# A change to a kernel

A Trainium2 kernel in raw Bass. Each change is traced through the code before it is run; then its result is given, and at the end why.

## The inputs

From the reference program:

~~~python
kernel_name = 'mk_macaron_d2_jaxref_r8_f95d7f'
~~~

The reference program's inputs, by name, type and shape:

~~~text
L0_attn_x: float32 [32, 256, 128]
L0_attn_Wq: float32 [128, 128]
L0_attn_bq: float32 [128]
L0_attn_Wd: float32 [128, 32]
L0_attn_bd: float32 [32]
L0_attn_Wu: float32 [32, 256]
L0_attn_bu: float32 [256]
L0_attn_Wo: float32 [128, 128]
L0_attn_bo: float32 [128]
L0_ffn_weight: float32 [128, 128]
L0_ffn_aux_weight1: float32 [128, 128]
L0_ffn_aux_weight2: float32 [128, 128]
L0_ffn_bias: float32 [128]
L1_attn_Q: float32 [64, 128, 16]
L1_attn_K: float32 [64, 128, 16]
L1_attn_V: float32 [64, 128, 16]
L1_attn_W: float32 [128, 64, 16]
L1_ffn_w_freq_real: float32 [128, 128]
L1_ffn_w_freq_imag: float32 [128, 128]
L1_ffn_bias: float32 [128]
~~~

## The kernel

This version passes the check below. Parts that the changes do not touch are left out, as marked.

~~~python
import concourse.bass as bass
import numpy as np
from concourse import mybir
from contextlib import ExitStack
F32 = mybir.dt.float32
F32R = mybir.dt.float32r
BF16 = mybir.dt.bfloat16
ALU = mybir.AluOpType
ACT = mybir.ActivationFunctionType
AX = mybir.AxisListType
B, T, D = 32, 256, 128
P = 128
TILES = B * T // P
BT = T // P
G = 16
GT = TILES // G
GB = B // G
GW = GT * D
H0, R = 16, 32
E0 = D // H0
H, DQ, DV = 16, 64, 64
PAIRS = H // 2
EPS = 1e-5
Z_EPS = 1e-6
MASKED = -3.0e38
SCORE_SCALE = 1.0 / D
OUT_SCALE = 1.0 / H
LEAD = 3
class Count:
    def __init__(self, i, step=1, base=0):
        self.i, self.step, self.base = i, step, base
# ... lines 32 to 38 left out
    __rmul__ = __mul__
def count(n):
    return n.i * n.step + n.base if isinstance(n, Count) else n
def groups(eng, stages):
    def turn(t):
        for lead, f in stages:
            if 0 <= t + lead < G:
                f(t + lead, (t + lead) % 2)
    for t in range(-LEAD, 2):
        turn(t)
    last = (G - LEAD) // 2
    with eng.Fori(1, last) as i:
        for j in range(2):
            for lead, f in stages:
                f(Count(i, 2, j + lead), (j + lead) % 2)
    for t in range(2 * last, G):
        turn(t)
def batches(eng, batch):
    batch(0, 0, first=True)
    batch(1, 1)
    with eng.Fori(1, B // 2 - 1) as i:
        for j in range(2):
            batch(Count(i, 2, j), j)
    batch(B - 2, 0)
    batch(B - 1, 1, last=True)
def above_0(n):
    return isinstance(n, Count) or n > 0
def build(nc, x, Wq, bq, Wd, bd, Wu, bu, Wo, bo, W1, W2, W3, ffn_bias, Q, K, V, W, w_re, w_im, fft_bias, dft, out):
    ctx = ExitStack()
    with ctx:
        def sb(name, shape, dt=F32):
            return ctx.enter_context(nc.sbuf_tensor(name, shape, dt))
        def sem(name):
            return ctx.enter_context(nc.semaphore(name))
        x_all = sb("x_all", [P, TILES * D])
        ident = sb("ident", [P, P])
        mask = sb("mask", [P, T])
        ones_bf = sb("ones_bf", [P, 512], BF16)
        head_mask = sb("head_mask", [P, 4, P])
        wq_s = sb("wq_s", [P, D]); wd_s = sb("wd_s", [P, R]); wu_s = sb("wu_s", [R, 2 * D])
        bd_s = sb("bd_s", [R, 1]); wo_s = sb("wo_s", [P, D])
        w123_s = sb("w123_s", [P, 3, D]); wre_s = sb("wre_s", [P, D]); wim_s = sb("wim_s", [P, D])
        dft_s = sb("dft_s", [P, 3, D])
        rows = sb("rows", [1, 4 * D + 2 * D])
        BQ, BFFN, BFFT, BO, BU = 0, D, 2 * D, 3 * D, 4 * D
# ... lines 84 to 92 left out
        biasq_bf = sb("biasq_bf", [P, P], BF16)
        FFN_B, FFT_B, BO_B, KV_B = range(4)
# ... lines 95 to 99 left out
        wz = sb("wz", [P, PAIRS, D])
        half_neg = sb("half_neg", [P, GT]); eps_t = sb("eps_t", [P, GT])
        bst = sb("bst", [P, 2, GT, 6]); mv = sb("mv", [P, 2, GT, 2])
        veps = sb("veps", [P, 2, GT]); rstd = sb("rstd", [P, 2, GT])
        pause = sb("pause", [P, 5])
        xn = sb("xn", [P, 2, GW])
        xT = sb("xT", [P, 2, GW])
        th = sb("th", [P, 2, GW])
        eq = sb("eq", [P, GW]); ek = sb("ek", [P, GT, P])
        phq = sb("phq", [P, 2, GW]); phk = sb("phk", [P, GT, P])
        vones = sb("vones", [P, GT, 2 * P])
        cbd = sb("cbd", [P, GB, 2 * P])
        zr = sb("zr", [P, GW]); yT0 = sb("yT0", [P, GW])
        x_hi = sb("x_hi", [P, 2, T], F32R); x_lo = sb("x_lo", [P, 2, T], F32R)
        u_hi = sb("u_hi", [P, 2, 2, T], F32R); u_lo = sb("u_lo", [P, 2, 2, T], F32R)
        neg_max = sb("neg_max", [P, 2, 4]); rsum = sb("rsum", [P, 2, 4]); rinv = sb("rinv", [P, 2, 4])
# ... lines 116 to 119 left out
        ps = ctx.enter_context(nc.psum_tensor("ps", [P, 8, 512], F32))
        in_first = sem("in_first"); in_rest = sem("in_rest")
        in_small = sem("in_small"); in_qk = sem("in_qk"); in_vw = sem("in_vw")
        pool_const = sem("pool_const");
        su_pe = sem("su_pe"); su_ev = sem("su_ev"); su_row = sem("su_row"); su_x = sem("su_x")
        su_hi = sem("su_hi"); su_lo = sem("su_lo"); w_heads_ready = sem("w_heads_ready")
        stats_done = sem("stats_done"); mv_ready = sem("mv_ready")
        pool_step = sem("pool_step"); rstd_ready = sem("rstd_ready")
        xn_ready = sem("xn_ready"); tr_done = sem("tr_done"); xT_ready = sem("xT_ready")
        mm_done = sem("mm_done"); th_ready = sem("th_ready"); x_ready = sem("x_ready")
        q_done = sem("q_done"); kv_done = sem("kv_done"); ek_ready = sem("ek_ready"); eq_ready = sem("eq_ready"); v0_ready = sem("v0_ready"); phi_ready = sem("phi_ready")
        ctx_done = sem("ctx_done"); cbd_ready = sem("cbd_ready"); nd_done = sem("nd_done")
        den_ready = sem("den_ready"); zr_ready = sem("zr_ready"); y0_ready = sem("y0_ready")
        u_done = sem("u_done"); uhi_ready = sem("uhi_ready"); ulo_ready = sem("ulo_ready")
        s_done = sem("s_done"); max_ready = sem("max_ready"); exp_ready = sem("exp_ready")
        rinv_ready = sem("rinv_ready"); pn_ready = sem("pn_ready"); pt_done = sem("pt_done")
# ... lines 136 to 141 left out
        SMALL_LOADS = 16
        def xg(g, t=0, n=GT):
            return x_all[:, bass.ds(count(g * GW + t * D), n * D)]
        def xb(b, t=0, n=BT):
            return x_all[:, bass.ds(count(b * (BT * D) + t * D), n * D)]
        LIN_Q, LIN_KV, LIN_C, LIN_N, LIN_D, LIN_O = 1, 2, 4, 5, 6, 7
        kv = ps[:, LIN_KV:LIN_KV + 2, :].rearrange("p b (t n) -> p (b t) n", n=2 * P)
        BANK_OUT = 2
        BANK_U, BANK_S, BANK_X, BANK_T = 0, 1, 5, 6
        y_bank = ps[:, BANK_T + 1, 512 - T:512]
        FFN1, LIN, FFN2, SPEC1, SPEC2 = range(5)
        X_BEFORE = {FFN1: 0, LIN: G, FFN2: 2 * G, SPEC1: 3 * G, SPEC2: 4 * G + B}
        X_SOFT = 4 * G
        LN_SOFT = 4 * G
        def ln_no(phase, g):
            return g + (phase * G if phase < SPEC2 else LN_SOFT + B)
        V_TURN = 4
        @block.sync
        def _(sp):
            def tiles_of(a, b0, b1):
                return a[b0:b1].rearrange("b (t p) d -> p (b t) d", p=P)
            sp.dma_start(x_all[:, 0:2 * GW].rearrange("p (t d) -> p t d", d=D), tiles_of(x, 0, 2 * GB)).then_inc(in_first, 16)
            sp.dma_start(x_all[:, 2 * GW:].rearrange("p (t d) -> p t d", d=D), tiles_of(x, 2 * GB, B)).then_inc(in_rest, 16)
            sp.dma_start(q_raw, Q.rearrange("q d h -> q (d h)")).then_inc(in_qk, 16)
            sp.dma_start(k_raw, K.rearrange("q d h -> q (d h)")).then_inc(in_qk, 16)
            sp.dma_start(v_raw, V.rearrange("q d h -> q (d h)")).then_inc(in_vw, 16)
            sp.dma_start(w_raw, W.rearrange("d v h -> d (v h)")).then_inc(in_vw, 16)
            with sp.Fori(0, G) as i:
                g = Count(i)
                sp.wait_ge(x_ready, count(g + (X_BEFORE[SPEC2] + 1)))
                sp.dma_start(out[bass.ds(count(g * GB), GB)].rearrange("b (t p) d -> p (b t) d", p=P),
                             xg(g).rearrange("p (t d) -> p t d", d=D)).then_inc(out_done, 16)
            sp.wait_ge(out_done, 16 * G)
        @block.gpsimd
        def _(pool):
            nc.gpsimd.memset(ident[:], 0.0).then_inc(pool_step, 1)
            nc.gpsimd.memset(mask[:], 0.0).then_inc(pool_step, 1)
            nc.gpsimd.memset(head_mask[:], 1.0).then_inc(pool_step, 1)
            nc.gpsimd.memset(half_neg[:], -0.5)
            nc.gpsimd.memset(eps_t[:], EPS)
            nc.gpsimd.memset(ones_bf[:], 1.0)
            nc.gpsimd.memset(vones[:], 1.0)
            pool.wait_ge(pool_step, 3)
            nc.gpsimd.affine_select(out=ident[:], in_=ident[:], compare_op=ALU.not_equal, fill=1.0, base=0,
                                    pattern=[[-1, P]], channel_multiplier=1).then_inc(pool_const, 1)
            nc.gpsimd.affine_select(out=mask[:], in_=mask[:], compare_op=ALU.is_ge, fill=MASKED, base=P,
                                    pattern=[[-1, T]], channel_multiplier=1).then_inc(pool_const, 1)
            hm = head_mask[:].rearrange("p a (h e) -> p (a h) e", e=E0)
            nc.gpsimd.affine_select(out=hm, in_=hm, compare_op=ALU.is_ge, fill=0.0, base=0,
                                    pattern=[[0, 4], [-E0, H0], [0, E0]], channel_multiplier=1).then_inc(pool_step, 1)
            pool.wait_ge(pool_step, 4)
            nc.gpsimd.affine_select(out=hm, in_=hm, compare_op=ALU.is_ge, fill=0.0, base=E0 - 1,
                                    pattern=[[0, 4], [E0, H0], [0, E0]], channel_multiplier=-1).then_inc(pool_const, 1)
            POOL0 = 4
            pool.wait_ge(in_vw, 32)
            nc.gpsimd.tensor_copy(w_heads.rearrange("d (h v) -> d h v", h=H),
                                  w_raw.rearrange("d (v h) -> d h v", h=H)).then_inc(w_heads_ready, 1)
            def inv_std(n, j, w):
                pool.wait_ge(mv_ready, count(n + 1))
                if above_0(n - 1):
                    pool.wait_ge(xn_ready, count(n - 1))
                nc.gpsimd.tensor_tensor(veps[:, j, 0:w], mv[:, j, 0:w, 1], eps_t[:, 0:w], ALU.add).then_inc(pool_step, 1)
                pool.wait_ge(pool_step, count(n + (POOL0 + 1)))
                nc.gpsimd.tensor_tensor(rstd[:, j, 0:w], veps[:, j, 0:w], half_neg[:, 0:w], ALU.pow).then_inc(rstd_ready, 1)
            for phase in (FFN1, LIN, FFN2, SPEC1):
                groups(pool, [(2, lambda g, j: inv_std(ln_no(phase, g), j, GT))])
            def scale_probs(n, j):
                pool.wait_ge(rinv_ready, count(n + 1))
                r = rinv[:, j, :].rearrange("p (h q) -> p h q", h=2)
                nc.gpsimd.tensor_tensor(pr[:, j, :, 0, :], pr[:, j, :, 0, :],
                                        r[:, :, 0:1].to_broadcast([P, 2, P]), ALU.mult)
                nc.gpsimd.tensor_tensor(pr[:, j, :, 1:3, :].rearrange("p h b k -> p h (b k)"),
                                        pr[:, j, :, 1:3, :].rearrange("p h b k -> p h (b k)"),
                                        r[:, :, 1:2].to_broadcast([P, 2, 2 * P]), ALU.mult).then_inc(pn_ready, 1)
            inv_std(LN_SOFT, 0, BT)
            def batch(b, jb, first=False, last=False):
                for p in range(PAIRS):
                    scale_probs(b * PAIRS + p, p % 2)
                    if p == 1 and not last:
                        inv_std(b + (LN_SOFT + 1), 1 - jb, BT)
            batches(pool, batch)
            groups(pool, [(2, lambda g, j: inv_std(ln_no(SPEC2, g), j, GT))])
        @block.vector
        def _(dve):
            nc.vector.memset(bias_bf[:], 0.0)
# ... lines 227 to 276 left out
            def stats(n, xs, w, j, x_at):
                if above_0(x_at):
                    dve.wait_ge(x_ready, count(x_at))
                for t in range(w):
                    last = nc.vector.bn_stats(bst[:, j, t, :], xs(t))
                last.then_inc(stats_done, 1)
                dve.wait_ge(stats_done, count(n + 1))
                nc.vector.memset(pause[:, 4:5], 0.0)
                for t in range(w):
                    last = nc.vector.bn_aggr(mv[:, j, t, :], bst[:, j, t, :])
                last.then_inc(mv_ready, 1)
            def normalise(n, xs, w, j):
                dve.wait_ge(rstd_ready, count(n + 1))
                if above_0(n - 1):
                    dve.wait_ge(tr_done, count(n - 1))
                for t in range(w):
                    last = nc.vector.tensor_scalar(xn[:, j, t * D:(t + 1) * D], xs(t), mv[:, j, t, 0:1],
                                                   rstd[:, j, t:t + 1], ALU.subtract, ALU.mult)
                last.then_inc(xn_ready, 1)
            def g_stats(phase):
                return lambda g, j: stats(ln_no(phase, g), lambda t: xg(g, t, 1), GT, j,
                                          {FFN1: 0, SPEC2: X_BEFORE[SPEC2]}.get(phase, g + ((phase - 1) * G + 1)))
            def g_norm(phase):
                return lambda g, j: normalise(ln_no(phase, g), lambda t: xg(g, t, 1), GT, j)
            dve.wait_ge(in_first, 16)
            dve.wait_ge(in_rest, 16)
            def add_tanh(k):
                def f(g, j):
                    dve.wait_ge(th_ready, count(g + (k * G + 1)))
                    nc.vector.scalar_tensor_tensor(out=xg(g), in0=th[:, j, :], scalar=0.5, in1=xg(g),
                                                   op0=ALU.mult, op1=ALU.add).then_inc(x_ready, 1)
                return f
            def add_bank(done, base, bank):
                def f(g, j):
                    dve.wait_ge(done, count(g + (base + 1)))
                    nc.vector.tensor_tensor(xg(g), ps[:, bank(j), :], xg(g), ALU.add).then_inc(x_ready, 1)
                return f
            groups(dve, [(3, g_stats(FFN1)), (2, g_norm(FFN1)), (0, add_tanh(0))])
            def phi_k(g, j):
                dve.wait_ge(v0_ready, count(g + 1))
                if above_0(g):
                    dve.wait_ge(ctx_done, count(g))
                nc.vector.scalar_tensor_tensor(out=phk[:], in0=ek[:], scalar=1.0, in1=kv[:, :, 0:P],
                                               op0=ALU.min, op1=ALU.max).then_inc(phi_ready, 1)
            def phi_q(g, j):
# ... lines 322 to 324 left out
                nc.vector.scalar_tensor_tensor(out=phq[:, j, :], in0=eq[:], scalar=1.0, in1=ps[:, LIN_Q, :],
                                               op0=ALU.min, op1=ALU.max).then_inc(phi_ready, 1)
            def context_mask(g, j):
                dve.wait_ge(ctx_done, count(g + 1))
                if above_0(g):
                    dve.wait_ge(nd_done, count(g))
                nc.vector.tensor_tensor(cbd[:].rearrange("p b n -> p (b n)"), ps[:, LIN_C, :],
                                        head_mask[:].rearrange("p a n -> p (a n)"), ALU.mult).then_inc(cbd_ready, 1)
            def z_and_y(g, j):
                dve.wait_ge(den_ready, count(g + 1))
                nc.vector.reciprocal(zr[:], zr[:]).then_inc(zr_ready, 1)
                dve.wait_ge(zr_ready, count(g + 1))
                dve.wait_ge(mm_done, count(g + G))
                nc.vector.tensor_tensor(yT0[:], ps[:, LIN_N, :], zr[:], ALU.mult).then_inc(y0_ready, 1)
            groups(dve, [(2, g_norm(LIN)), (1, phi_k), (1, phi_q), (3, g_stats(LIN)), (0, z_and_y),
                         (1, context_mask), (0, add_bank(mm_done, G, lambda j: LIN_O))])
            groups(dve, [(3, g_stats(FFN2)), (2, g_norm(FFN2)), (0, add_tanh(1))])
            groups(dve, [(3, g_stats(SPEC1)), (2, g_norm(SPEC1)), (0, add_bank(mm_done, 3 * G, lambda j: BANK_OUT + j))])
            def ln_soft_stats(b, j):
                stats(b + LN_SOFT, lambda t: xb(b, t, 1), BT, j, 4 * G)
            def ln_soft_norm(b, j):
                normalise(b + LN_SOFT, lambda t: xb(b, t, 1), BT, j)
# ... lines 347 to 374 left out
            def probs_T(n, j):
                dve.wait_ge(pt_done, count(n + 1))
                if above_0(n - 1):
                    dve.wait_ge(pv_done, count(n - 1))
                nc.vector.tensor_copy(pT[:, j].rearrange("p h b q -> p (h b q)")[:, 0:512],
                                      ps[:, BANK_T, :]).then_inc(pTa_ready, 1)
            def add_z(b, j):
                dve.wait_ge(w_done, count(b + 1))
                nc.vector.tensor_tensor(xb(b), ps[:, BANK_X, 0:BT * D], xb(b), ALU.add).then_inc(x_ready, 1)
# ... lines 384 to 391 left out
            def batch(b, jb, first=False, last=False):
                for p in range(PAIRS):
                    n, j = b * PAIRS + p, p % 2
                    inv_sum(n, j)
                    if not (first and p == 0):
                        probs_T(n - 1, 1 - j)
                    if not (last and p >= PAIRS - 3):
                        u_low(n + 3, 1 - j)
                    if not (last and p >= PAIRS - 2):
                        mask_scores(n + 2, j)
                    if p == 0 and not last:
                        ln_soft_stats(b + 1, 1 - jb)
                    if p == 1 and not first:
                        add_z(b - 1, 1 - jb)
                    if p == 1 and not last:
                        ln_soft_norm(b + 1, 1 - jb)
                    if p == 2 and not last:
                        x_low(b + 1, 1 - jb)
            batches(dve, batch)
            probs_T(B * PAIRS - 1, 1)
            add_z(B - 1, 1)
            groups(dve, [(3, g_stats(SPEC2)), (2, g_norm(SPEC2)), (0, add_bank(mm_done, 4 * G, lambda j: BANK_OUT + j))])
        @block.scalar
        def _(act):
            for dst, src in ((w123_s[:, 0, :], W1), (w123_s[:, 1, :], W2), (w123_s[:, 2, :], W3), (wd_s[:], Wd),
# ... lines 417 to 437 left out
            for i in range(2):
                act.wait_ge(su_pe, count(9 + i))
                nc.scalar.copy(v_hi[:, 512 * i:512 * i + 512], ps[:, 4 + i, :]).then_inc(su_hi, 1)
            for i in range(2):
                act.wait_ge(su_pe, count(11 + i))
                nc.scalar.mul(wz[:, 4 * i:4 * i + 4, :].rearrange("p h d -> p (h d)"), ps[:, 6 + i, :], OUT_SCALE).then_inc(su_ev, 1)
            def xT_out(phase):
                def f(g, j):
                    act.wait_ge(tr_done, count(ln_no(phase, g) + 1))
                    if phase == LIN and (isinstance(g, Count) or g >= 2):
                        act.wait_ge(q_done, count(g - 1))
                        act.wait_ge(kv_done, count(g - 1))
                    else:
                        if above_0(g + (phase * G - 1)):
                            act.wait_ge(mm_done, count(g + (phase * G - 1)))
                    nc.scalar.copy(xT[:, j, :], ps[:, 0 if phase == LIN else j, :]).then_inc(xT_ready, 1)
                return f
            def tanh(phase, k):
                def f(g, j):
                    act.wait_ge(mm_done, count(g + (phase * G + 1)))
                    if above_0(g + (phase * G - 1)):
                        act.wait_ge(x_ready, count(g + (phase * G - 1)))
                    nc.scalar.activation(th[:, j, :], ps[:, BANK_OUT + j, :], ACT.Tanh).then_inc(th_ready, 1)
                return f
            def exp_k(g, j):
                act.wait_ge(kv_done, count(g + 1))
                if above_0(2 * g - 1):
                    act.wait_ge(phi_ready, count(2 * g - 1))
                nc.scalar.activation(ek[:], kv[:, :, 0:P], ACT.Exp, bias=-1.0).then_inc(ek_ready, 1)
                if above_0(g):
                    act.wait_ge(ctx_done, count(g))
                nc.scalar.copy(vones[:, :, 0:P], kv[:, :, P:2 * P]).then_inc(v0_ready, 1)
            def exp_q(g, j):
                act.wait_ge(q_done, count(g + 1))
                if above_0(2 * g):
                    act.wait_ge(phi_ready, count(2 * g))
                nc.scalar.activation(eq[:], ps[:, LIN_Q, :], ACT.Exp, bias=-1.0).then_inc(eq_ready, 1)
            def denominator(g, j):
                act.wait_ge(nd_done, count(g + 1))
                if above_0(g):
                    act.wait_ge(y0_ready, count(g))
                nc.scalar.activation(zr[:], ps[:, LIN_D, :], ACT.Identity, bias=Z_EPS).then_inc(den_ready, 1)
            groups(act, [(1, xT_out(FFN1)), (0, tanh(FFN1, 0))])
            groups(act, [(1, exp_q), (1, exp_k), (0, denominator), (2, xT_out(LIN))])
            groups(act, [(1, xT_out(FFN2)), (0, tanh(FFN2, 1))])
            groups(act, [(1, xT_out(SPEC1))])
            def x_high(b, j):
                act.wait_ge(tr_done, count(b + (LN_SOFT + 1)))
                if above_0(2 * PAIRS * (b - 1)):
                    act.wait_ge(s_done, count(2 * PAIRS * (b - 1)))
                nc.scalar.copy(x_hi[:, j, :], ps[:, BANK_X, 0:T]).then_inc(xhi_ready, 1)
# ... lines 489 to 507 left out
            def probs_T(n, j):
                act.wait_ge(pt_done, count(n + 1))
                if above_0(n - 1):
                    act.wait_ge(pv_done, count(n - 1))
                nc.scalar.copy(pT[:, j].rearrange("p h b q -> p (h b q)")[:, 512:768], ps[:, BANK_T + 1, 0:256]).then_inc(pTb_ready, 1)
# ... lines 513 to 532 left out
            def batch(b, jb, first=False, last=False):
                for p in range(PAIRS):
                    n, j = b * PAIRS + p, p % 2
                    if not (first and p == 0):
                        probs_T(n - 1, 1 - j)
                    if not (last and p >= PAIRS - 3):
                        u_high(n + 3, 1 - j)
                    if not (last and p >= PAIRS - 1):
                        exp_tile(n + 1, 1 - j, 0)
                    if p > 0:
                        y_out(b, jb, p - 1)
                    elif not first:
                        y_out(b - 1, 1 - jb, PAIRS - 1)
                    if not (last and p >= PAIRS - 1):
                        exp_tile(n + 1, 1 - j, 1)
                    if p == 2 and not last:
                        x_high(b + 1, 1 - jb)
                    if p >= V_TURN and not last:
                        values_out(b + 1, 1 - jb, p - V_TURN)
            batches(act, batch)
            probs_T(B * PAIRS - 1, 1)
            y_out(B - 1, 1, PAIRS - 1)
            groups(act, [(1, xT_out(SPEC2))])
        @block.tensor
        def _(pe):
            mm, tr = nc.tensor.matmul, nc.tensor.transpose
# ... lines 559 to 603 left out
            def transpose(phase):
                def f(g, j):
                    n = g + phase * G
                    pe.wait_ge(xn_ready, count(ln_no(phase, g) + 1))
                    if phase == LIN or g == 0:
                        if above_0(n):
                            pe.wait_ge(xT_ready, count(n))
                    else:
                        if above_0(n - 1):
                            pe.wait_ge(xT_ready, count(n - 1))
                    if g == 1:
                        if above_0(X_BEFORE[phase]):
                            pe.wait_ge(x_ready, count(X_BEFORE[phase]))
                    for t in range(GT):
                        last = tr(ps[:, 0 if phase == LIN else j, t * P:(t + 1) * P], xn[:, j, t * D:(t + 1) * D], ident[:])
                    last.then_inc(tr_done, 1)
                return f
            def product(phase, w, bias, freed, before):
                def f(g, j):
                    pe.wait_ge(xT_ready, count(g + (phase * G + 1)))
                    if above_0(g + (before - 1)):
                        pe.wait_ge(freed, count(g + (before - 1)))
                    bank = ps[:, BANK_OUT + j, :]
                    mm(bank, ones_bf[:, 0:P], bias_bf[:, bias, :], start=True, stop=False, skip_group_check=True)
                    for t in range(GT):
                        last = mm(bank[:, t * D:(t + 1) * D], xT[:, j, t * P:(t + 1) * P], w, start=False, stop=True,
                                  skip_group_check=True)
                    last.then_inc(mm_done, 1)
                return f
            groups(pe, [(1, transpose(FFN1)), (0, product(FFN1, wc[:], FFN_B, th_ready, 0))])
            def lin_project(g, j):
                if g == 0:
                    pe.wait_ge(x_ready, G)
                pe.wait_ge(xT_ready, count(g + (G + 1)))
                if above_0(2 * g):
                    pe.wait_ge(phi_ready, count(2 * g))
                if above_0(g):
                    pe.wait_ge(v0_ready, count(g))
                mm(ps[:, LIN_Q, :], biasq_bf[:], ones_bf[:], start=True, stop=False, skip_group_check=True)
                mm(ps[:, LIN_Q, :], wq_s[:], xT[:, j, :], start=False, stop=True, skip_group_check=True).then_inc(q_done, 1)
                for k in range(2):
                    bank = ps[:, LIN_KV + k, :]
                    mm(bank, ones_bf[:, 0:P], bias_bf[:, KV_B, :], start=True, stop=False, skip_group_check=True)
                    for t in range(2):
                        last = mm(bank[:, t * 2 * D:(t + 1) * 2 * D], xT[:, j, (2 * k + t) * P:(2 * k + t + 1) * P],
                                  wkv[:], start=False, stop=True, skip_group_check=True)
                last.then_inc(kv_done, 1)
            def lin_context(g, j):
                pe.wait_ge(phi_ready, count(2 * g + 1))
                if above_0(g):
                    pe.wait_ge(cbd_ready, count(g))
                for b in range(GB):
                    for t in range(BT):
                        last = mm(ps[:, LIN_C, b * 2 * P:(b + 1) * 2 * P], phk[:, b * BT + t, :], vones[:, b * BT + t, :],
                                  start=(t == 0), stop=(t == BT - 1))
                last.then_inc(ctx_done, 1)
            def lin_outputs(g, j):
                pe.wait_ge(cbd_ready, count(g + 1))
                pe.wait_ge(phi_ready, count(2 * g + 2))
                if above_0(g):
                    pe.wait_ge(y0_ready, count(g))
                for bank, at in ((LIN_D, P), (LIN_N, 0)):
                    for b in range(GB):
                        last = mm(ps[:, bank, b * T:(b + 1) * T], cbd[:, b, at:at + P], phq[:, j, b * T:(b + 1) * T],
                                  start=True, stop=True)
                last.then_inc(nd_done, 1)
            def lin_project_out(g, j):
                pe.wait_ge(y0_ready, count(g + 1))
                pe.wait_ge(x_ready, count(g + G))
                mm(ps[:, LIN_O, :], ones_bf[:, 0:P], bias_bf[:, BO_B, :], start=True, stop=False, skip_group_check=True)
                for t in range(GT):
                    last = mm(ps[:, LIN_O, t * D:(t + 1) * D], yT0[:, t * P:(t + 1) * P], wo_s[:], start=False, stop=True,
                              skip_group_check=True)
                last.then_inc(mm_done, 1)
            groups(pe, [(1, lin_project), (0, lin_outputs), (2, transpose(LIN)), (1, lin_context), (0, lin_project_out)])
            groups(pe, [(1, transpose(FFN2)), (0, product(FFN2, wc[:], FFN_B, th_ready, G))])
            groups(pe, [(1, transpose(SPEC1)), (0, product(SPEC1, circ[:], FFT_B, x_ready, 3 * G))])
            def x_transpose(b, j):
                pe.wait_ge(xn_ready, count(b + (LN_SOFT + 1)))
                for t in range(BT):
                    last = tr(ps[:, BANK_X, t * P:(t + 1) * P], xn[:, j, t * D:(t + 1) * D], ident[:])
                last.then_inc(tr_done, 1)
# ... lines 686 to 787 left out
            products(B * PAIRS - 1, PAIRS - 1, 1, 1)
            pe.wait_ge(x_ready, X_SOFT + B - 1)
            project_out(B - 1, 1)
            groups(pe, [(1, transpose(SPEC2)),
                        (0, product(SPEC2, circ[:], FFT_B, x_ready, X_BEFORE[SPEC2]))])
_INS = ["L0_attn_x", "L0_attn_Wq", "L0_attn_bq", "L0_attn_Wd", "L0_attn_bd", "L0_attn_Wu", "L0_attn_bu",
        "L0_attn_Wo", "L0_attn_bo", "L0_ffn_weight", "L0_ffn_aux_weight1", "L0_ffn_aux_weight2", "L0_ffn_bias",
        "L1_attn_Q", "L1_attn_K", "L1_attn_V", "L1_attn_W", "L1_ffn_w_freq_real", "L1_ffn_w_freq_imag", "L1_ffn_bias"]
# ... lines 796 to 798 left out
def kernel(**inputs):
# ... lines 800 to 803 left out
    for name in _INS:
        a = np.ascontiguousarray(inputs[name])
        arrays[name] = a
        args.append(nc.dram_tensor(name, a.shape, mybir.dt.from_np(a.dtype), kind="ExternalInput").ap())
    arrays["dft"] = dft_tables()
    args.append(nc.dram_tensor("dft", (D, 3 * D), F32, kind="ExternalInput").ap())
    args.append(nc.dram_tensor("out", (B, T, D), F32, kind="ExternalOutput").ap())
# ... lines 811 to 814 left out
~~~

## The check

Each version is built for the chip and then run in the instruction-level simulator with its race detector on. The run must end, and the outputs must be finite and agree with the reference within bounds. A version can fail by a data race, a semaphore race, a deadlock, NaN or inf, wrong values, a read of memory that it has not written, or a refusal by the build. The simulator fills memory that was never written with NaN and refuses most reads of bytes that still belong to an earlier tile. The race detector takes semaphore waits and drains, with what follows from them, as order. Queue order serves between TensorE's matmuls and transposes, except in the row-tile case below; on another engine it does not order a compute instruction's write after an earlier compute instruction's read, whatever the distance. It also counts as data races, when nothing orders them, two engines on one PSUM bank and 32-partition quadrant, reads included; two matmuls from different row tiles of one tiling mode into one bank and quadrant; and two Pool instructions in which different Q7 cores both read or both write the same 16 partitions, the cores being counted from each operand's start partition. A wait on an engine's compute instruction covers its earlier compute instructions. Most reads of SBUF or PSUM bytes last written under another tensor's name are refused, padding included.

## Change 1, to the kernel above

~~~diff
--- before.py
+++ after.py
@@ -39,20 +39,27 @@
     __rmul__ = __mul__
 def count(n):
     return n.i * n.step + n.base if isinstance(n, Count) else n
-def groups(eng, stages):
-    def turn(t):
+def phases(eng, plan):
+    def turn(stages, t):
         for lead, f in stages:
             if 0 <= t + lead < G:
                 f(t + lead, (t + lead) % 2)
-    for t in range(-LEAD, 2):
-        turn(t)
     last = (G - LEAD) // 2
-    with eng.Fori(1, last) as i:
-        for j in range(2):
-            for lead, f in stages:
-                f(Count(i, 2, j + lead), (j + lead) % 2)
-    for t in range(2 * last, G):
-        turn(t)
+    before = []
+    for stages in plan:
+        for t in range(-LEAD, 2):
+            if t < 0:
+                turn(before, G + t)
+            turn(stages, t)
+        with eng.Fori(1, last) as i:
+            for j in range(2):
+                for lead, f in stages:
+                    f(Count(i, 2, j + lead), (j + lead) % 2)
+        for t in range(2 * last, G - LEAD):
+            turn(stages, t)
+        before = stages
+    for t in range(G - LEAD, G):
+        turn(before, t)
 def batches(eng, batch):
     batch(0, 0, first=True)
     batch(1, 1)
@@ -74,7 +81,7 @@
         ident = sb("ident", [P, P])
         mask = sb("mask", [P, T])
         ones_bf = sb("ones_bf", [P, 512], BF16)
-        head_mask = sb("head_mask", [P, 4, P])
+        head_mask = sb("head_mask", [P, GB, P])
         wq_s = sb("wq_s", [P, D]); wd_s = sb("wd_s", [P, R]); wu_s = sb("wu_s", [R, 2 * D])
         bd_s = sb("bd_s", [R, 1]); wo_s = sb("wo_s", [P, D])
         w123_s = sb("w123_s", [P, 3, D]); wre_s = sb("wre_s", [P, D]); wim_s = sb("wim_s", [P, D])
@@ -100,16 +107,19 @@
         wz = sb("wz", [P, PAIRS, D])
         half_neg = sb("half_neg", [P, GT]); eps_t = sb("eps_t", [P, GT])
         bst = sb("bst", [P, 2, GT, 6]); mv = sb("mv", [P, 2, GT, 2])
-        veps = sb("veps", [P, 2, GT]); rstd = sb("rstd", [P, 2, GT])
+        veps = sb("veps", [P, 2, GT]); rstd = sb("rstd", [P, 2, GT]); minus_1 = sb("minus_1", [P, GT])
+        neg_mean = sb("neg_mean", [P, 2, GT]); shift = sb("shift", [P, 2, GT])
+        act_pause = sb("act_pause", [P, 2])
         pause = sb("pause", [P, 5])
         xn = sb("xn", [P, 2, GW])
         xT = sb("xT", [P, 2, GW])
         th = sb("th", [P, 2, GW])
         eq = sb("eq", [P, GW]); ek = sb("ek", [P, GT, P])
         phq = sb("phq", [P, 2, GW]); phk = sb("phk", [P, GT, P])
-        vones = sb("vones", [P, GT, 2 * P])
-        cbd = sb("cbd", [P, GB, 2 * P])
-        zr = sb("zr", [P, GW]); yT0 = sb("yT0", [P, GW])
+        vones = sb("vones", [P, GT, P + 1])
+        cbd = sb("cbd", [P, GB, P + H0])
+        den = sb("den", [P, GT, H0]); zr = sb("zr", [P, GT, H0])
+        y0 = sb("y0", [P, GT, P]); yT0 = sb("yT0", [P, GW])
         x_hi = sb("x_hi", [P, 2, T], F32R); x_lo = sb("x_lo", [P, 2, T], F32R)
         u_hi = sb("u_hi", [P, 2, 2, T], F32R); u_lo = sb("u_lo", [P, 2, 2, T], F32R)
         neg_max = sb("neg_max", [P, 2, 4]); rsum = sb("rsum", [P, 2, 4]); rinv = sb("rinv", [P, 2, 4])
@@ -125,11 +135,12 @@
         su_hi = sem("su_hi"); su_lo = sem("su_lo"); w_heads_ready = sem("w_heads_ready")
         stats_done = sem("stats_done"); mv_ready = sem("mv_ready")
         pool_step = sem("pool_step"); rstd_ready = sem("rstd_ready")
-        xn_ready = sem("xn_ready"); tr_done = sem("tr_done"); xT_ready = sem("xT_ready")
+        shift_ready = sem("shift_ready"); neg_mean_ready = sem("neg_mean_ready")
+        xn_ready = sem("xn_ready"); xn_act_ready = sem("xn_act_ready"); tr_done = sem("tr_done"); xT_ready = sem("xT_ready")
         mm_done = sem("mm_done"); th_ready = sem("th_ready"); x_ready = sem("x_ready")
         q_done = sem("q_done"); kv_done = sem("kv_done"); ek_ready = sem("ek_ready"); eq_ready = sem("eq_ready"); v0_ready = sem("v0_ready"); phi_ready = sem("phi_ready")
         ctx_done = sem("ctx_done"); cbd_ready = sem("cbd_ready"); nd_done = sem("nd_done")
-        den_ready = sem("den_ready"); zr_ready = sem("zr_ready"); y0_ready = sem("y0_ready")
+        den_ready = sem("den_ready"); zr_ready = sem("zr_ready"); y0_ready = sem("y0_ready"); y0t_done = sem("y0t_done"); yT0_ready = sem("yT0_ready")
         u_done = sem("u_done"); uhi_ready = sem("uhi_ready"); ulo_ready = sem("ulo_ready")
         s_done = sem("s_done"); max_ready = sem("max_ready"); exp_ready = sem("exp_ready")
         rinv_ready = sem("rinv_ready"); pn_ready = sem("pn_ready"); pt_done = sem("pt_done")
@@ -144,9 +155,10 @@
             return x_all[:, bass.ds(count(g * GW + t * D), n * D)]
         def xb(b, t=0, n=BT):
             return x_all[:, bass.ds(count(b * (BT * D) + t * D), n * D)]
-        LIN_Q, LIN_KV, LIN_C, LIN_N, LIN_D, LIN_O = 1, 2, 4, 5, 6, 7
+        LIN_Q, LIN_KV, LIN_C, LIN_N, LIN_O = 1, 2, 4, 5, 7
         kv = ps[:, LIN_KV:LIN_KV + 2, :].rearrange("p b (t n) -> p (b t) n", n=2 * P)
-        BANK_OUT = 2
+        num_den = ps[:, LIN_N:LIN_N + 2, :].rearrange("p b (t n) -> p (b t) n", n=2 * P)
+        BANK_OUT = 5
         BANK_U, BANK_S, BANK_X, BANK_T = 0, 1, 5, 6
         y_bank = ps[:, BANK_T + 1, 512 - T:512]
         FFN1, LIN, FFN2, SPEC1, SPEC2 = range(5)
@@ -155,6 +167,9 @@
         LN_SOFT = 4 * G
         def ln_no(phase, g):
             return g + (phase * G if phase < SPEC2 else LN_SOFT + B)
+        ACT_TILES = 2
+        def act_no(phase, n):
+            return n - B if phase == SPEC2 else n
         V_TURN = 4
         @block.sync
         def _(sp):
@@ -179,6 +194,7 @@
             nc.gpsimd.memset(head_mask[:], 1.0).then_inc(pool_step, 1)
             nc.gpsimd.memset(half_neg[:], -0.5)
             nc.gpsimd.memset(eps_t[:], EPS)
+            nc.gpsimd.memset(minus_1[:], -1.0)
             nc.gpsimd.memset(ones_bf[:], 1.0)
             nc.gpsimd.memset(vones[:], 1.0)
             pool.wait_ge(pool_step, 3)
@@ -188,23 +204,31 @@
                                     pattern=[[-1, T]], channel_multiplier=1).then_inc(pool_const, 1)
             hm = head_mask[:].rearrange("p a (h e) -> p (a h) e", e=E0)
             nc.gpsimd.affine_select(out=hm, in_=hm, compare_op=ALU.is_ge, fill=0.0, base=0,
-                                    pattern=[[0, 4], [-E0, H0], [0, E0]], channel_multiplier=1).then_inc(pool_step, 1)
+                                    pattern=[[0, GB], [-E0, H0], [0, E0]], channel_multiplier=1).then_inc(pool_step, 1)
             pool.wait_ge(pool_step, 4)
             nc.gpsimd.affine_select(out=hm, in_=hm, compare_op=ALU.is_ge, fill=0.0, base=E0 - 1,
-                                    pattern=[[0, 4], [E0, H0], [0, E0]], channel_multiplier=-1).then_inc(pool_const, 1)
+                                    pattern=[[0, GB], [E0, H0], [0, E0]], channel_multiplier=-1).then_inc(pool_const, 1)
             POOL0 = 4
             pool.wait_ge(in_vw, 32)
             nc.gpsimd.tensor_copy(w_heads.rearrange("d (h v) -> d h v", h=H),
                                   w_raw.rearrange("d (v h) -> d h v", h=H)).then_inc(w_heads_ready, 1)
-            def inv_std(n, j, w):
+            def inv_std(n, j, w, phase=None):
                 pool.wait_ge(mv_ready, count(n + 1))
                 if above_0(n - 1):
                     pool.wait_ge(xn_ready, count(n - 1))
+                if w == GT and above_0(act_no(phase, n) - 1):
+                    pool.wait_ge(xn_act_ready, count(act_no(phase, n) - 1))
                 nc.gpsimd.tensor_tensor(veps[:, j, 0:w], mv[:, j, 0:w, 1], eps_t[:, 0:w], ALU.add).then_inc(pool_step, 1)
                 pool.wait_ge(pool_step, count(n + (POOL0 + 1)))
                 nc.gpsimd.tensor_tensor(rstd[:, j, 0:w], veps[:, j, 0:w], half_neg[:, 0:w], ALU.pow).then_inc(rstd_ready, 1)
-            for phase in (FFN1, LIN, FFN2, SPEC1):
-                groups(pool, [(2, lambda g, j: inv_std(ln_no(phase, g), j, GT))])
+                if w == GT:
+                    nc.gpsimd.tensor_tensor(neg_mean[:, j, :], mv[:, j, :, 0], minus_1[:], ALU.mult).then_inc(neg_mean_ready, 1)
+                    pool.wait_ge(rstd_ready, count(n + 1))
+                    pool.wait_ge(neg_mean_ready, count(act_no(phase, n) + 1))
+                    nc.gpsimd.tensor_tensor(shift[:, j, :], neg_mean[:, j, :], rstd[:, j, :], ALU.mult).then_inc(shift_ready, 1)
+            def g_inv_std(phase):
+                return lambda g, j: inv_std(ln_no(phase, g), j, GT, phase)
+            phases(pool, [[(2, g_inv_std(phase))] for phase in (FFN1, LIN, FFN2, SPEC1)])
             def scale_probs(n, j):
                 pool.wait_ge(rinv_ready, count(n + 1))
                 r = rinv[:, j, :].rearrange("p (h q) -> p h q", h=2)
@@ -220,7 +244,7 @@
                     if p == 1 and not last:
                         inv_std(b + (LN_SOFT + 1), 1 - jb, BT)
             batches(pool, batch)
-            groups(pool, [(2, lambda g, j: inv_std(ln_no(SPEC2, g), j, GT))])
+            phases(pool, [[(2, g_inv_std(SPEC2))]])
         @block.vector
         def _(dve):
             nc.vector.memset(bias_bf[:], 0.0)
@@ -297,7 +321,7 @@
                 return lambda g, j: stats(ln_no(phase, g), lambda t: xg(g, t, 1), GT, j,
                                           {FFN1: 0, SPEC2: X_BEFORE[SPEC2]}.get(phase, g + ((phase - 1) * G + 1)))
             def g_norm(phase):
-                return lambda g, j: normalise(ln_no(phase, g), lambda t: xg(g, t, 1), GT, j)
+                return lambda g, j: normalise(ln_no(phase, g), lambda t: xg(g, t, 1), GT - ACT_TILES, j)
             dve.wait_ge(in_first, 16)
             dve.wait_ge(in_rest, 16)
             def add_tanh(k):
@@ -311,7 +335,6 @@
                     dve.wait_ge(done, count(g + (base + 1)))
                     nc.vector.tensor_tensor(xg(g), ps[:, bank(j), :], xg(g), ALU.add).then_inc(x_ready, 1)
                 return f
-            groups(dve, [(3, g_stats(FFN1)), (2, g_norm(FFN1)), (0, add_tanh(0))])
             def phi_k(g, j):
                 dve.wait_ge(v0_ready, count(g + 1))
                 if above_0(g):
@@ -328,18 +351,26 @@
                 dve.wait_ge(ctx_done, count(g + 1))
                 if above_0(g):
                     dve.wait_ge(nd_done, count(g))
-                nc.vector.tensor_tensor(cbd[:].rearrange("p b n -> p (b n)"), ps[:, LIN_C, :],
-                                        head_mask[:].rearrange("p a n -> p (a n)"), ALU.mult).then_inc(cbd_ready, 1)
+                c = ps[:, LIN_C, :].rearrange("p (b n) -> p b n", b=GB)
+                nc.vector.tensor_tensor(cbd[:, :, 0:P], c[:, :, 0:P], head_mask[:], ALU.mult)
+                nc.vector.tensor_tensor(cbd[:, :, P:], head_mask[:].rearrange("p b (h e) -> p b h e", e=E0)[:, :, :, 0],
+                                        c[:, :, P:P + 1].to_broadcast([P, GB, H0]), ALU.mult).then_inc(cbd_ready, 1)
             def z_and_y(g, j):
+                dve.wait_ge(nd_done, count(g + 1))
+                nc.vector.tensor_scalar(den[:], num_den[:, :, P:P + H0], Z_EPS, None, ALU.add).then_inc(den_ready, 1)
                 dve.wait_ge(den_ready, count(g + 1))
-                nc.vector.reciprocal(zr[:], zr[:]).then_inc(zr_ready, 1)
+                nc.vector.reciprocal(zr[:], den[:]).then_inc(zr_ready, 1)
                 dve.wait_ge(zr_ready, count(g + 1))
-                dve.wait_ge(mm_done, count(g + G))
-                nc.vector.tensor_tensor(yT0[:], ps[:, LIN_N, :], zr[:], ALU.mult).then_inc(y0_ready, 1)
-            groups(dve, [(2, g_norm(LIN)), (1, phi_k), (1, phi_q), (3, g_stats(LIN)), (0, z_and_y),
-                         (1, context_mask), (0, add_bank(mm_done, G, lambda j: LIN_O))])
-            groups(dve, [(3, g_stats(FFN2)), (2, g_norm(FFN2)), (0, add_tanh(1))])
-            groups(dve, [(3, g_stats(SPEC1)), (2, g_norm(SPEC1)), (0, add_bank(mm_done, 3 * G, lambda j: BANK_OUT + j))])
+                if above_0(g):
+                    dve.wait_ge(y0t_done, count(g))
+                nc.vector.tensor_tensor(y0[:].rearrange("p t (h e) -> p t h e", e=E0),
+                                        num_den[:, :, 0:P].rearrange("p t (h e) -> p t h e", e=E0),
+                                        zr[:].unsqueeze(3).to_broadcast([P, GT, H0, E0]), ALU.mult).then_inc(y0_ready, 1)
+            phases(dve, [[(3, g_stats(FFN1)), (2, g_norm(FFN1)), (0, add_tanh(0))],
+                         [(2, g_norm(LIN)), (0, z_and_y), (3, g_stats(LIN)), (1, phi_k), (1, phi_q),
+                          (0, add_bank(mm_done, G, lambda j: LIN_O)), (1, context_mask)],
+                         [(3, g_stats(FFN2)), (2, g_norm(FFN2)), (0, add_tanh(1))],
+                         [(3, g_stats(SPEC1)), (2, g_norm(SPEC1)), (0, add_bank(mm_done, 3 * G, lambda j: BANK_OUT + j))]])
             def ln_soft_stats(b, j):
                 stats(b + LN_SOFT, lambda t: xb(b, t, 1), BT, j, 4 * G)
             def ln_soft_norm(b, j):
@@ -410,7 +441,7 @@
             batches(dve, batch)
             probs_T(B * PAIRS - 1, 1)
             add_z(B - 1, 1)
-            groups(dve, [(3, g_stats(SPEC2)), (2, g_norm(SPEC2)), (0, add_bank(mm_done, 4 * G, lambda j: BANK_OUT + j))])
+            phases(dve, [[(3, g_stats(SPEC2)), (2, g_norm(SPEC2)), (0, add_bank(mm_done, 4 * G, lambda j: BANK_OUT + j))]])
         @block.scalar
         def _(act):
             for dst, src in ((w123_s[:, 0, :], W1), (w123_s[:, 1, :], W2), (w123_s[:, 2, :], W3), (wd_s[:], Wd),
@@ -441,6 +472,18 @@
             for i in range(2):
                 act.wait_ge(su_pe, count(11 + i))
                 nc.scalar.mul(wz[:, 4 * i:4 * i + 4, :].rearrange("p h d -> p (h d)"), ps[:, 6 + i, :], OUT_SCALE).then_inc(su_ev, 1)
+            def act_norm(phase):
+                def f(g, j):
+                    n = ln_no(phase, g)
+                    act.wait_ge(shift_ready, count(act_no(phase, n) + 1))
+                    if above_0(n - 1):
+                        act.wait_ge(tr_done, count(n - 1))
+                    nc.scalar.copy(act_pause[:, j:j + 1], shift[:, j, 0:1])
+                    for t in range(GT - ACT_TILES, GT):
+                        last = nc.scalar.activation(xn[:, j, t * D:(t + 1) * D], xg(g, t, 1), ACT.Identity,
+                                                    bias=shift[:, j, t:t + 1], scale=rstd[:, j, t:t + 1])
+                    last.then_inc(xn_act_ready, 1)
+                return f
             def xT_out(phase):
                 def f(g, j):
                     act.wait_ge(tr_done, count(ln_no(phase, g) + 1))
@@ -464,6 +507,7 @@
                 if above_0(2 * g - 1):
                     act.wait_ge(phi_ready, count(2 * g - 1))
                 nc.scalar.activation(ek[:], kv[:, :, 0:P], ACT.Exp, bias=-1.0).then_inc(ek_ready, 1)
+            def values_lin(g, j):
                 if above_0(g):
                     act.wait_ge(ctx_done, count(g))
                 nc.scalar.copy(vones[:, :, 0:P], kv[:, :, P:2 * P]).then_inc(v0_ready, 1)
@@ -472,15 +516,14 @@
                 if above_0(2 * g):
                     act.wait_ge(phi_ready, count(2 * g))
                 nc.scalar.activation(eq[:], ps[:, LIN_Q, :], ACT.Exp, bias=-1.0).then_inc(eq_ready, 1)
-            def denominator(g, j):
-                act.wait_ge(nd_done, count(g + 1))
-                if above_0(g):
-                    act.wait_ge(y0_ready, count(g))
-                nc.scalar.activation(zr[:], ps[:, LIN_D, :], ACT.Identity, bias=Z_EPS).then_inc(den_ready, 1)
-            groups(act, [(1, xT_out(FFN1)), (0, tanh(FFN1, 0))])
-            groups(act, [(1, exp_q), (1, exp_k), (0, denominator), (2, xT_out(LIN))])
-            groups(act, [(1, xT_out(FFN2)), (0, tanh(FFN2, 1))])
-            groups(act, [(1, xT_out(SPEC1))])
+            def y0T_out(g, j):
+                act.wait_ge(y0t_done, count(g + 1))
+                act.wait_ge(mm_done, count(g + G))
+                nc.scalar.copy(yT0[:], ps[:, LIN_C, :]).then_inc(yT0_ready, 1)
+            phases(act, [[(2, act_norm(FFN1)), (0, tanh(FFN1, 0)), (1, xT_out(FFN1))],
+                         [(2, act_norm(LIN)), (1, exp_k), (0, y0T_out), (1, values_lin), (1, exp_q), (2, xT_out(LIN))],
+                         [(2, act_norm(FFN2)), (0, tanh(FFN2, 1)), (1, xT_out(FFN2))],
+                         [(2, act_norm(SPEC1)), (1, xT_out(SPEC1))]])
             def x_high(b, j):
                 act.wait_ge(tr_done, count(b + (LN_SOFT + 1)))
                 if above_0(2 * PAIRS * (b - 1)):
@@ -552,7 +595,7 @@
             batches(act, batch)
             probs_T(B * PAIRS - 1, 1)
             y_out(B - 1, 1, PAIRS - 1)
-            groups(act, [(1, xT_out(SPEC2))])
+            phases(act, [[(2, act_norm(SPEC2)), (1, xT_out(SPEC2))]])
         @block.tensor
         def _(pe):
             mm, tr = nc.tensor.matmul, nc.tensor.transpose
@@ -605,15 +648,14 @@
                 def f(g, j):
                     n = g + phase * G
                     pe.wait_ge(xn_ready, count(ln_no(phase, g) + 1))
-                    if phase == LIN or g == 0:
+                    pe.wait_ge(xn_act_ready, count(n + 1))
+                    if phase == LIN or isinstance(g, int) and g == 0:
                         if above_0(n):
                             pe.wait_ge(xT_ready, count(n))
-                    else:
-                        if above_0(n - 1):
-                            pe.wait_ge(xT_ready, count(n - 1))
-                    if g == 1:
-                        if above_0(X_BEFORE[phase]):
-                            pe.wait_ge(x_ready, count(X_BEFORE[phase]))
+                    elif above_0(n - 1):
+                        pe.wait_ge(xT_ready, count(n - 1))
+                    if phase == FFN2 and isinstance(g, int) and g == 1:
+                        pe.wait_ge(phi_ready, 2 * G)
                     for t in range(GT):
                         last = tr(ps[:, 0 if phase == LIN else j, t * P:(t + 1) * P], xn[:, j, t * D:(t + 1) * D], ident[:])
                     last.then_inc(tr_done, 1)
@@ -621,6 +663,8 @@
             def product(phase, w, bias, freed, before):
                 def f(g, j):
                     pe.wait_ge(xT_ready, count(g + (phase * G + 1)))
+                    if phase == FFN2 and isinstance(g, int) and g == 0:
+                        pe.wait_ge(y0_ready, G)
                     if above_0(g + (before - 1)):
                         pe.wait_ge(freed, count(g + (before - 1)))
                     bank = ps[:, BANK_OUT + j, :]
@@ -630,17 +674,11 @@
                                   skip_group_check=True)
                     last.then_inc(mm_done, 1)
                 return f
-            groups(pe, [(1, transpose(FFN1)), (0, product(FFN1, wc[:], FFN_B, th_ready, 0))])
-            def lin_project(g, j):
-                if g == 0:
-                    pe.wait_ge(x_ready, G)
+            def keys_values(g, j):
                 pe.wait_ge(xT_ready, count(g + (G + 1)))
-                if above_0(2 * g):
-                    pe.wait_ge(phi_ready, count(2 * g))
                 if above_0(g):
                     pe.wait_ge(v0_ready, count(g))
-                mm(ps[:, LIN_Q, :], biasq_bf[:], ones_bf[:], start=True, stop=False, skip_group_check=True)
-                mm(ps[:, LIN_Q, :], wq_s[:], xT[:, j, :], start=False, stop=True, skip_group_check=True).then_inc(q_done, 1)
+                    pe.wait_ge(phi_ready, count(2 * g - 1))
                 for k in range(2):
                     bank = ps[:, LIN_KV + k, :]
                     mm(bank, ones_bf[:, 0:P], bias_bf[:, KV_B, :], start=True, stop=False, skip_group_check=True)
@@ -648,36 +686,49 @@
                         last = mm(bank[:, t * 2 * D:(t + 1) * 2 * D], xT[:, j, (2 * k + t) * P:(2 * k + t + 1) * P],
                                   wkv[:], start=False, stop=True, skip_group_check=True)
                 last.then_inc(kv_done, 1)
+            def queries(g, j):
+                if above_0(2 * g):
+                    pe.wait_ge(phi_ready, count(2 * g))
+                mm(ps[:, LIN_Q, :], biasq_bf[:], ones_bf[:], start=True, stop=False, skip_group_check=True)
+                mm(ps[:, LIN_Q, :], wq_s[:], xT[:, j, :], start=False, stop=True, skip_group_check=True).then_inc(q_done, 1)
             def lin_context(g, j):
                 pe.wait_ge(phi_ready, count(2 * g + 1))
                 if above_0(g):
-                    pe.wait_ge(cbd_ready, count(g))
+                    pe.wait_ge(yT0_ready, count(g))
                 for b in range(GB):
                     for t in range(BT):
-                        last = mm(ps[:, LIN_C, b * 2 * P:(b + 1) * 2 * P], phk[:, b * BT + t, :], vones[:, b * BT + t, :],
+                        last = mm(ps[:, LIN_C, b * 2 * P:b * 2 * P + P + 1], phk[:, b * BT + t, :], vones[:, b * BT + t, :],
                                   start=(t == 0), stop=(t == BT - 1))
                 last.then_inc(ctx_done, 1)
             def lin_outputs(g, j):
                 pe.wait_ge(cbd_ready, count(g + 1))
                 pe.wait_ge(phi_ready, count(2 * g + 2))
+                if isinstance(g, int) and g == 0:
+                    pe.wait_ge(th_ready, G)
                 if above_0(g):
                     pe.wait_ge(y0_ready, count(g))
-                for bank, at in ((LIN_D, P), (LIN_N, 0)):
-                    for b in range(GB):
-                        last = mm(ps[:, bank, b * T:(b + 1) * T], cbd[:, b, at:at + P], phq[:, j, b * T:(b + 1) * T],
-                                  start=True, stop=True)
+                for t in range(GT):
+                    last = mm(num_den[:, t, 0:P + H0], phq[:, j, t * P:(t + 1) * P], cbd[:, t // BT, :],
+                              start=True, stop=True, skip_group_check=True)
                 last.then_inc(nd_done, 1)
+            def y0_transpose(g, j):
+                pe.wait_ge(y0_ready, count(g + 1))
+                for t in range(GT):
+                    last = tr(ps[:, LIN_C, t * P:(t + 1) * P], y0[:, t, :], ident[:])
+                last.then_inc(y0t_done, 1)
             def lin_project_out(g, j):
-                pe.wait_ge(y0_ready, count(g + 1))
+                pe.wait_ge(yT0_ready, count(g + 1))
                 pe.wait_ge(x_ready, count(g + G))
                 mm(ps[:, LIN_O, :], ones_bf[:, 0:P], bias_bf[:, BO_B, :], start=True, stop=False, skip_group_check=True)
                 for t in range(GT):
                     last = mm(ps[:, LIN_O, t * D:(t + 1) * D], yT0[:, t * P:(t + 1) * P], wo_s[:], start=False, stop=True,
                               skip_group_check=True)
                 last.then_inc(mm_done, 1)
-            groups(pe, [(1, lin_project), (0, lin_outputs), (2, transpose(LIN)), (1, lin_context), (0, lin_project_out)])
-            groups(pe, [(1, transpose(FFN2)), (0, product(FFN2, wc[:], FFN_B, th_ready, G))])
-            groups(pe, [(1, transpose(SPEC1)), (0, product(SPEC1, circ[:], FFT_B, x_ready, 3 * G))])
+            phases(pe, [[(0, product(FFN1, wc[:], FFN_B, th_ready, 0)), (1, transpose(FFN1))],
+                        [(0, lin_outputs), (1, keys_values), (0, y0_transpose), (1, queries), (0, lin_project_out),
+                         (1, lin_context), (2, transpose(LIN))],
+                        [(0, product(FFN2, wc[:], FFN_B, th_ready, G)), (1, transpose(FFN2))],
+                        [(0, product(SPEC1, circ[:], FFT_B, x_ready, 3 * G)), (1, transpose(SPEC1))]])
             def x_transpose(b, j):
                 pe.wait_ge(xn_ready, count(b + (LN_SOFT + 1)))
                 for t in range(BT):
@@ -788,8 +839,7 @@
             products(B * PAIRS - 1, PAIRS - 1, 1, 1)
             pe.wait_ge(x_ready, X_SOFT + B - 1)
             project_out(B - 1, 1)
-            groups(pe, [(1, transpose(SPEC2)),
-                        (0, product(SPEC2, circ[:], FFT_B, x_ready, X_BEFORE[SPEC2]))])
+            phases(pe, [[(0, product(SPEC2, circ[:], FFT_B, x_ready, X_BEFORE[SPEC2])), (1, transpose(SPEC2))]])
 _INS = ["L0_attn_x", "L0_attn_Wq", "L0_attn_bq", "L0_attn_Wd", "L0_attn_bd", "L0_attn_Wu", "L0_attn_bu",
         "L0_attn_Wo", "L0_attn_bo", "L0_ffn_weight", "L0_ffn_aux_weight1", "L0_ffn_aux_weight2", "L0_ffn_bias",
         "L1_attn_Q", "L1_attn_K", "L1_attn_V", "L1_attn_W", "L1_ffn_w_freq_real", "L1_ffn_w_freq_imag", "L1_ffn_bias"]
~~~

### Trace

1. The diff, in order.
- `groups` becomes `phases`, interleaving the last three turns of one phase with turns -3..-1 of the next.
- `head_mask` is `[P, GB, P]`. New SBUF: `minus_1`, `neg_mean`, `shift`, `act_pause`, `den`, `y0`. `vones` is P+1 wide, `cbd` P+16 wide, `zr` per head.
- New semaphores: `shift_ready`, `neg_mean_ready`, `xn_act_ready`, `y0t_done`, `yT0_ready`.
- PSUM: `LIN_D` goes, `num_den` covers banks 5 and 6, `BANK_OUT` moves from 2 to 5.
- Pool: memset of `minus_1`. `inv_std` gains an `xn_act_ready` wait, a `neg_mean` multiply that reads `mv`, and a `shift` multiply.
- DVE: `normalise` takes two tiles, the mask gets two writes, `z_and_y` is rewritten, LIN stages are reordered.
- ACT: `act_norm` for tiles 2 and 3, `values_lin` split off, `y0T_out` added, `denominator` removed.
- PE: `transpose` waits, split projections, `y0_transpose`, new LIN order.

2. `phases` by hand. G=16, LEAD=3, `last`=6. Turns -3..1 are unrolled, the loop covers 2..11, then 12, then 13..15 with the next phase. At t=-3 the old phase runs turn 13 (leads 0,1,2 give 13,14,15) and the new one runs lead 3 at g=0. At t=-1 the old phase runs lead 0 at 15 and the new runs leads 1,2,3 at 0,1,2. Each stage covers 0..15 once. With `count(i*2 + j+lead)`, i=1 and lead 0 starts at 2, after unrolled turns 0 and 1. Coverage holds.

3. Does the entry to LIN deadlock? At t=-2 PE transposes LIN 0, and at t=-1 it runs `keys_values(0)`, `queries(0)`, `lin_context(0)`, then transpose 1. ACT at t=-1 runs `exp_k(0)`, `values_lin(0)`, `exp_q(0)`, then `xT_out` for 1. DVE runs `phi_k(0)` on `v0_ready` 1, `phi_q`, then `context_mask(0)` on `ctx_done` 1. Each wait points at something issued earlier, and transpose 1 needs `xT_ready` 17, raised by ACT a turn before. No cycle appears there.

4. Bank 4 is shared by context and the transposed y0. `y0_transpose(g)` waits `y0_ready` g+1, which follows the DVE mask of g. `lin_context(g+1)` waits `yT0_ready` g+1, after ACT has copied bank 4. Both reuses are closed by those lines. At turn t PE issues `y0_transpose(t)` before `lin_context(t+1)`, so the order agrees.

5. Are banks 5 and 6 safe across phases? `lin_outputs(0)` waits `th_ready, G`, so the last FFN1 tanh has read them. `product(FFN2)` at g=0 waits `y0_ready, G`, so the last `z_and_y` has read them. Closed. The moving width of `cbd` is P+16 = 144, and `num_den[:, t, 0:144]` stays inside 256 columns, two blocks to a bank; `start=True` overwrites, and nothing accumulates across blocks.

6. Does Pool overwrite `rstd` or `shift` while ACT reads them? `inv_std(n)` waits `xn_act_ready` n-1, so `act_norm(n-2)`, the last reader of slot j, is finished. SPEC2 numbering: `ln_no` = 64+32+g and `act_no` subtracts 32, giving 64+g, continuous after 63. `act_norm` waits `shift_ready` n+1, which covers the earlier `rstd` on Pool. Inside Pool, `shift` waits `rstd_ready` n+1 and `neg_mean_ready`, so its own reads are ordered.

7. `mv` has a new reader. Pool's order in `inv_std(n)` is: `veps` from `mv[..., 1]`, then `rstd` with `.then_inc(rstd_ready, 1)`, and only afterwards
`nc.gpsimd.tensor_tensor(neg_mean[:, j, :], mv[:, j, :, 0], minus_1[:], ALU.mult).then_inc(neg_mean_ready, 1)`.
The writer is DVE's `bn_aggr(mv[:, j, t, :], bst[:, j, t, :])`, which comes back to slot j two groups later. What holds it until the Pool read has ended?

8. First trips on DVE in FFN1, with stages `(3, g_stats), (2, g_norm), (0, add_tanh)`:
- t=-3: stats(0) writes `mv` slot 0, `mv_ready` 1.
- t=-2: stats(1) writes slot 1. norm(0) waits `rstd_ready` ≥ 1, with no `tr_done` wait since n-1 is -1.
- t=-1: stats(2) has `x_at` 0, so no `x_ready` wait. It does `bn_stats`, waits its own `stats_done` 3, does a memset of `pause`, then `bn_aggr` into slot 0.

The only wait on Pool's group-0 work is `rstd_ready` ≥ 1. That covers `veps(0)` and `rstd(0)` but not `neg_mean(0)`, which Pool issues after it. DVE never waits on `neg_mean_ready`. `shift_ready` is waited by ACT, and reaches DVE only through `xn_act_ready`, PE and `tr_done`: the first DVE wait on it is norm(2), `tr_done` ≥ 1, at t=0, later than stats(2). So Pool's read of `mv[:, 0, :, 0]` and DVE's write of `mv[:, 0, t, :]` are unordered, and the bytes are the same mean elements.

9. Is it closed from the other side? Pool's `inv_std(0)` waits only `mv_ready` ≥ 1, satisfied by stats(0), and cannot require stats(2) to be later. The left-out DVE setup lines precede stats(0), hence precede `mv_ready` 1, and cannot cover `neg_mean(0)`.

10. A middle trip: FFN1 turn 4 runs stats(7), after norm(5) of turn 3. norm(5) waits `rstd_ready` 6 and `tr_done` 4; `tr_done` 4 covers group 3 only. `add_tanh(3)` depends on group 3. `neg_mean(5)` reads slot 1 and stats(7) writes slot 1, again with no edge. In LIN the order is norm(t+2), then stats(t+3): norm(m-1) waits `rstd_ready` m, behind which lies `neg_mean(m-2)`, so steady LIN is ordered. FFN2 and SPEC1 use the FFN1 order, and their `x_ready` waits are on DVE's own adds, which adds nothing.

11. Remaining places. `act_norm` writes `xn` tiles 2 and 3 after `tr_done` n-1, and transpose waits both `xn_ready` and `xn_act_ready`. `y0` is rewritten after `y0t_done` g. `den` is rewritten in turn g+1, after the same engine waited `zr_ready`. `minus_1` is written on Pool ahead of the `affine_select` that raises `pool_step` to 4, and Pool waits for that 4 before any use. GpSimd touches no PSUM in the new lines, consistent with the Trainium skill's PSUM page.

12. Weighing. Phase merging, PSUM reuse and numbering close. The unordered pair on `mv` holds on every schedule as far as semaphores go, first at stats(2) against `neg_mean(0)`. In real time Pool's small op may finish before DVE gets there, but the detector goes by ordering edges. Values would probably be right, and no deadlock is seen. The forecast is a data race on `mv` in the first phase.

Verdict before the run: it fails with a data race (chance of passing: 7 in 100).

### Result

The version failed with a data race.

~~~text
RaceCondition: Single-core race (core 0)
WRITE(mv) without proper synchronization with prior op READ(mv) which is Pool instruction #21, but this WRITE is only synchronized with Pool instructions through #20.
Prior Instruction I-108 :  PL TensorTensor out=[dt.float32@neg_mean_set:[[8, 128], [1, 4]]] in=[dt.float32@mv_set:[[16, 128], [2, 4]], dt.float32@minus_1_set:[[4, 128], [1, 4]]] op=AluOpType.mult  update:S[neg_mean_ready]++1
Current Instruction I-981 : DVE BNStatsAggregate out=[dt.float32@mv_set:[[16, 128], [1, 2]]] in=[dt.float32@bst_set:[[48, 128], [1, 6]]] 
~~~

## Trying a fix

Steps 7 and 8 found it: Pool #21, I-108, is `neg_mean(0)` reading `mv`; DVE's I-981 is `bn_aggr` rewriting it, ordered only through #20, the `rstd` op. Issuing the added read before `rstd` puts it under `rstd_ready`, in every phase using `inv_std`.

~~~diff
--- before.py
+++ after.py
@@ -221,7 +221,8 @@
                 nc.gpsimd.tensor_tensor(veps[:, j, 0:w], mv[:, j, 0:w, 1], eps_t[:, 0:w], ALU.add).then_inc(pool_step, 1)
                 pool.wait_ge(pool_step, count(n + (POOL0 + 1)))
+                if w == GT:
+                    nc.gpsimd.tensor_tensor(neg_mean[:, j, :], mv[:, j, :, 0], minus_1[:], ALU.mult).then_inc(neg_mean_ready, 1)
                 nc.gpsimd.tensor_tensor(rstd[:, j, 0:w], veps[:, j, 0:w], half_neg[:, 0:w], ALU.pow).then_inc(rstd_ready, 1)
                 if w == GT:
-                    nc.gpsimd.tensor_tensor(neg_mean[:, j, :], mv[:, j, :, 0], minus_1[:], ALU.mult).then_inc(neg_mean_ready, 1)
                     pool.wait_ge(rstd_ready, count(n + 1))
                     pool.wait_ge(neg_mean_ready, count(act_no(phase, n) + 1))
~~~

Norm(n) waits `rstd_ready` n+1 and precedes stats(n+2) in every stage order, so both Pool reads of `mv` are then ordered. The `pool_step` wait still stands before the `neg_mean` write and covers the previous `shift` reads. No count changes, no new wait can form a cycle, and space is unchanged. The remaining risk is a second fault hidden by this early one, chiefly where banks 5 and 6 meet left-out softmax lines. Chance of passing: 84 in 100.

The patched version passed the check.

The run confirms that the reordering clears the reported race and that no second one was hidden; it says nothing of a chip, where the patched version was not run. The patch cures the fault with no added wait. It gives up one overlap: DVE's norm can no longer begin while Pool's `neg_mean` is still running. A wait on `neg_mean_ready` in `stats`, ahead of `bn_aggr`, would be another place to mend.

## Why change 1 failed

The deciding rule is the check's: a wait on an engine's compute instruction covers it and that engine's earlier compute instructions, not later ones. The kernel before the change read `mv` on Pool only in `veps`, ahead of the `rstd_ready` increment on which DVE's reuse of the slot rests.

A chip has the hazard too: the Trainium skill's architecture page calls unsynced concurrent access to one memory a real hazard, and a late read would take group 2's means.

The trace in hindsight. Step 8 decided it. Its claim that `shift_ready` "reaches DVE only through `xn_act_ready`, PE and `tr_done`" is false, because ACT's queue and `th_ready` are a second path. That path first reaches DVE at add_tanh(0) in turn 0, after stats(2), so the step's conclusion stands.

Step 10 is false for FFN1's middle trip: "`neg_mean(5)` reads slot 1 and stats(7) writes slot 1, again with no edge". In turn 3 ACT issues act_norm(5), which waits `shift_ready` 6, before tanh(3). DVE's add_tanh(3) waits `th_ready` 4, so stats(7) in turn 4 is ordered after `neg_mean(5)`. In FFN1 only stats(2) and stats(3) lack the edge. The same path orders steady FFN2, which step 10 also put with the exposed phases. SPEC1 has no tanh, so that path is missing there. The failing run settles only the first pair; in the patched version the `rstd_ready` wait covers the read in all these phases.

To carry over. When an added instruction reads a buffer after the increment that its writer's engine relies on for reuse, check that some wait which the writer makes before it overwrites the buffer covers the new read, directly or through other engines, starting with the first trips, where indirect paths through other engines do not exist yet.
